# A change to a kernel

A Trainium2 kernel in raw Bass. Each change is traced through the code before it is run; then its result is given, and at the end why.

## The inputs

From the reference program:

~~~python
kernel_name = 'mk_lm_tower_d1_tok_ids1024_r4_aff61f'
~~~

The reference program's inputs, by name, type and shape:

~~~text
x: int32 [4, 1024]
L0_tok_weights: float32 [1026, 256]
L0_attn_w_attn: float32 [768, 256]
L0_attn_w_proj: float32 [256, 256]
L0_ffn_w1: float32 [1024, 256]
L0_ffn_b1: float32 [1024]
L0_ffn_w2: float32 [256, 1024]
L0_ffn_b2: float32 [256]
~~~

## The kernel

This version passes the check below. Parts that the changes do not touch are left out, as marked.

~~~python
from contextlib import ExitStack
import concourse.bass as bass
from concourse import mybir
ALU = mybir.AluOpType
ACT = mybir.ActivationFunctionType
AX = mybir.AxisListType
BF16 = mybir.dt.bfloat16
F32 = mybir.dt.float32
I32 = mybir.dt.int32
U32 = mybir.dt.uint32
P = 128
PAD_IDX = 1.0
SEP_ID = 4.0
HEADS = 16
SLOT = 32
RG = P // SLOT
LN_EPS = 1e-5
QMAX = 127.0
MIN_RANGE = 1e-6
MIN_MEAN = 1e-8
ROUND = 12582912.0
MASKED = -1e30
NO_CAP = 1e9
def lm_tower_kernel(nc, tokens, table, w_attn, w_proj, w1, b1, w2, b2, out):
    B, T = tokens.shape
    C = table.shape[1]
    D = C // HEADS
    DV = D + 1
    HID = w1.shape[0]
    NT = T // P
    KC = C // P
    HC = HID // P
    PR = SLOT // D
    G4 = HEADS // RG
    HALF = P // 4 // 2
    RLAST = P - SLOT
    TAIL = T - P
    GT = 256
    NG = T // GT
    OWN = (1, 4)
    LAG = 4
    SHARED = [t for t in range(1, NT) if t not in OWN]
    assert (P, KC, G4, RG, B) == (128, 2, 4, 4, 4)
    with ExitStack() as ctx:
        def sb(name, shape, dt):
            return ctx.enter_context(nc.sbuf_tensor(name, shape, dt))
        def sem(name):
            return ctx.enter_context(nc.semaphore(name))
        h = sb("h", [P, B, NT, C], F32)
        zqT = sb("zqT", [P, KC, B * T], BF16)
        w1T = sb("w1T", [P, KC, HID], BF16)
        w2T = sb("w2T", [P, HC, C], BF16)
        gq = sb("gq", [P, NG, HC, GT], BF16)
        identf = sb("identf", [P, P], F32)
        identb = sb("identb", [P, P], BF16)
        ones3 = sb("ones3", [SLOT, P], BF16)
        b1T = sb("b1T", [P, HC], F32)
        b1s = sb("b1s", [P, HC], F32)
        b2p = sb("b2p", [SLOT, C], BF16)
        sc = sb("sc", [P, 32], F32)
        gm = sb("gm", [P, B * HC], F32)
        gbuf = sb("gbuf", [P, B, HC, T], F32)
        arena = gbuf[:, :, :, :].rearrange("p b c t -> p (b c t)")
        zf = arena[:, (B - 1) * HC * T:].rearrange("p (k n) -> p k n", k=KC)
        side = sb("side", [P, T + 384], F32)
        gqf = gq[:, :, :, :].rearrange("p i c n -> p (i c n)").bitcast(F32)
        zqf = zqT[:, :, :].rearrange("p k n -> p (k n)").bitcast(F32)
        areas = {"arena": arena[:, :(B - 1) * HC * T], "z": arena[:, (B - 1) * HC * T:], "side": side[:, :],
                 "gq": gqf, "zqT": zqf}
        top = {n: 0 for n in areas}
        def carve(words, dt=F32, area="arena"):
            a = areas[area][:, top[area]:top[area] + words]
            top[area] += words
            assert top[area] <= areas[area].shape[1], area
            return a if dt == F32 else a.bitcast(dt)
        wa = carve(3 * KC * C, area="z").rearrange("p (o c) -> p o c", c=C)
# ... lines 77 to 87 left out
        iota = carve(T, area="side")
# ... lines 89 to 107 left out
        nrow = carve(B * 2 * C).rearrange("p (b i c) -> p b i c", b=B, i=2)
        derow = carve(2 * B * 2 * HEADS).rearrange("p (i b u h) -> p i b u h", i=2, b=B, u=2)
        blockmask = carve(KC * HEADS).rearrange("p (k h) -> p k h", k=KC)
        sel127 = carve(HEADS)
        batchsel = carve(P)[0:B, :]
        cap = carve(1)
        jcol = carve(1)
        decol = carve(2)
        halves = carve(B * NT, area="side")
        causal = carve(P // 2, BF16)
        bd = carve(B * KC * 2 * HEADS).rearrange("p (b k i h) -> p b k i h", b=B, k=KC, i=2)
        gtab = osb.rearrange("p b n d -> p (b n d)")[:, 0:B * C].rearrange("p (b c) -> p b c", b=B)
        spare = carve(1, area="side")
        rowsel = carve(B, area="side")
        rowsc = carve(B, area="side")
        mcount = carve(TAIL, area="gq")
        den = carve(TAIL, area="gq")
        rtab = carve(TAIL, area="gq")
        stats = carve(B * NT * 6, area="side").rearrange("p (n s) -> p n s", s=6)
        mv = carve(B * NT * 2, area="side").rearrange("p (n s) -> p n s", s=2)
        rstd = carve(B * NT)
        nbias = carve(B * NT)
        z, added = (prob[:, n].rearrange("p h k -> p (h k)").rearrange("p (i b c) -> p i b c", i=2, b=B)
                    for n in range(2))
        zm = carve(NT)
        b2f = carve(C, area="gq")[0:3, :]
        b2r = carve(C, area="gq")[0:3, :]
        b2h = carve(3 * C // 2, BF16, area="gq")[0:3, :].rearrange("p (i c) -> p i c", i=3)
        b2s = carve(2 * C)[0:3, :].rearrange("p (i c) -> p i c", i=2)
        ones = carve(P)
        wsum = carve(4)
        b1r = carve(P)[0:HC, :]
        used = arena[:, (B - 1) * HC * T:]
        keys = used[:, 0:NT * G4 * P].rearrange("p (t n) -> p t n", t=NT)
        vals = used[:, NT * G4 * P:NT * (G4 * P + HEADS * DV)].rearrange("p (t n) -> p t n", t=NT)
        assert NT * (G4 * P + HEADS * DV) <= top["z"] - HC * C // 2
        probblk = prob[:, 0].rearrange("p (r g) k -> p r g k", r=RG)
        qblk, hblk = qT[:, 0, 0:KC * P], qT[:, 1, 0:C]
        kblk, vblk = carve(G4 * P), carve(HEADS * DV)
        xblk, xblkT = xh[:, 0, :], xhT[:, :, 0:P]
        yblk, yblkT = xh[:, 1, :], xhT[:, :, P:2 * P]
# ... lines 149 to 153 left out
        ps = ctx.enter_context(nc.psum_tensor("ps", [P, 8, 512], F32))
        ATT_SC, ATT_INV, EXP_SC, OUT_SC = 0, 2, 4, 5
        W_MAX, W_ALL, W_SC, W_INV = 6, 8, 10, 12
        Z_MAX, Z_ALL, Z_SC, Z_INV, S1 = 14, 15, 16, 17, 18
        G_MAX, G_ALL, G_SC, G_INV, S2 = 19, 20, 21, 22, 23
        RMAGIC, MARK = 24, 25
        def col(i, n=1):
            return sc[:, i:i + n]
        s_x, s_wa, s_wp, s_row, s_w1, s_w2, s_b1, s_b2, s_fill = [
            sem(n) for n in ("s_x", "s_wa", "s_wp", "s_row", "s_w1", "s_w2", "s_b1", "s_b2", "s_fill")]
        s_const = sem("s_const")
        s_poolc = sem("s_poolc")
        s_iota = sem("s_iota")
        s_dch = sem("s_dch")
        s_pch = sem("s_pch")
# ... lines 169 to 181 left out
        s_ln1 = sem("s_ln1")
# ... lines 183 to 214 left out
        s_R = sem("s_R")
        s_tail = sem("s_tail")
        s_added = sem("s_added")
# ... lines 218 to 230 left out
        s_zq = sem("s_zq")
        s_h1 = sem("s_h1")
        s_gelu = sem("s_gelu")
        s_gred = sem("s_gred")
        s_gmax = sem("s_gmax")
        s_gall = sem("s_gall")
        s_s2 = sem("s_s2")
        s_gr = sem("s_gr")
        s_gq = sem("s_gq")
        s_o = sem("s_o")
        s_fin = sem("s_fin")
        s_out = sem("s_out")
        s_b2p = sem("s_b2p")
        s_nb = sem("s_nb")
        s_Bones, s_Bidx, s_Bemb, s_Bmv, s_Bvar, s_Brstd, s_Bxh, s_BxT, s_BxTe, s_Bqkv, s_Bkv = [
            sem(n) for n in ("s_Bones", "s_Bidx", "s_Bemb", "s_Bmv", "s_Bvar", "s_Brstd", "s_Bxh", "s_BxT",
                             "s_BxTe", "s_Bqkv", "s_Bkv")]
        s_Bst, s_BS, s_Bsub, s_Bexp, s_BT, s_BTe, s_BO, s_BOe = [
            sem(n) for n in ("s_Bst", "s_BS", "s_Bsub", "s_Bexp", "s_BT", "s_BTe", "s_BO", "s_BOe")]
        s_By, s_ByT, s_ByTe, s_Bpr, s_Bh, s_Bd = [
            sem(n) for n in ("s_By", "s_ByT", "s_ByTe", "s_Bpr", "s_Bh", "s_Bd")]
        def standing_wait(eng, s, value):
            eng.compute_val(value)
            eng.wait_ge(s_nb, 1)
            eng.wait_ge(s, value)
        def head(r, g):
            return RG * PR * (g // PR) + PR * r + g % PR
        def jobbank(n):
            return 6 + n % 2 if n < 4 else 7
        def later_tiles(eng, begin, tile, end=None):
            eng.wait_ge(s_nb, 1)
            most = eng.value_load(nbi[0:1, B:B + 1], min_val=1, max_val=NT)
# ... lines 263 to 279 left out
        def key_blocks(eng, t, count, unit):
            with eng.Fori(0, t) as kb:
                unit(kb, eng.snap(count, min_val=0, max_val=B * NT * NT), False)
                eng.reg_add(count, count, 1)
            unit(t, eng.snap(count, min_val=0, max_val=B * NT * NT), True)
            eng.reg_add(count, count, 1)
        block = ctx.enter_context(nc.Block())
        @block.sync
        def _(sp):
            sp.dma_start(xs, tokens).then_inc(s_x, 16)
            sp.dma_start(wa, w_attn.rearrange("(o p) c -> p o c", p=P)).then_inc(s_wa, 16)
            sp.dma_start(b1r, b1.rearrange("(c p) -> c p", p=P)).then_inc(s_b1, 16)
            sp.dma_start(wp, w_proj.rearrange("(o p) c -> p o c", p=P)).then_inc(s_wp, 16)
            sp.dma_start(w1row, table[1:2, :].broadcast_to([P, C])).then_inc(s_row, 16)
            for b in range(B):
                sp.wait_ge(s_emb[b], 16)
            sp.dma_start(w1f.rearrange("p (o c) -> p o c", c=C),
                         w1.rearrange("(o p) c -> p o c", p=P)).then_inc(s_w1, 16)
            sp.dma_start(w2f.rearrange("p (o c) -> p o c", c=HID),
                         w2.rearrange("(o p) c -> p o c", p=P)).then_inc(s_w2, 16)
            sp.dma_start(b2f, b2.rearrange("(a c) -> a c", a=1).broadcast_to([3, C])).then_inc(s_b2, 16)
            sp.wait_ge(s_row, 16)
            for b in range(B):
                sp.dma_start(h[:, b, 1:, :], w1row.unsqueeze(1).broadcast_to([P, NT - 1, C])).then_inc(s_fill, 16)
            for n in range(B * NG):
                sp.wait_ge(s_fin, n + 1)
                b, t0 = n // NG, GT // P * (n % NG)
                sp.dma_start(out[b, t0 * P:t0 * P + GT, :].rearrange("(t p) c -> p t c", p=P),
                             h[:, b, t0:t0 + GT // P, :]).then_inc(s_out, 16)
            sp.wait_ge(s_out, 16 * B * NG)
        @block.gpsimd
        def _(pool):
            chain = [0]
            def link(ins):
                chain[0] += 1
                ins.then_inc(s_pch, 1)
                pool.wait_ge(s_pch, chain[0])
            g = nc.gpsimd
            g.iota(iota[:, 0:P], [[1, P]], base=0, channel_multiplier=0,
                   allow_small_or_imprecise_dtypes=True).then_inc(s_iota, 1)
            link(g.memset(identf[:, :], 0.0))
            g.affine_select(identf[:, :], identf[:, :], [[-1, P]], ALU.not_equal, 1.0, base=0,
                            channel_multiplier=1).then_inc(s_const, 1)
            pool.wait_ge(s_const, 1)
            g.tensor_copy(identb[:, :], identf[:, :]).then_inc(s_const, 1)
            g.memset(ones, 1.0).then_inc(s_const, 1)
            g.memset(vx.rearrange("p b h d -> p (b h) d")[:, :, D:DV], 1.0).then_inc(s_const, 1)
            link(g.memset(halves, -0.5))
            pool.wait_ge(s_idx, 1)
            for b in range(B):
                g.indirect_dma_start(h[:, b, 0, :], None, table,
                                     bass.IndirectOffsetOnAxis(ap=idx[:, b:b + 1], axis=0)).then_inc(s_emb[b], 16)
            g.iota(iota[:, P:T], [[1, T - P]], base=P, channel_multiplier=0,
                   allow_small_or_imprecise_dtypes=True).then_inc(s_iota, 1)
            link(g.memset(batchsel, 1.0))
            link(g.affine_select(batchsel, batchsel, [[1, P]], ALU.is_ge, 0.0, base=0, channel_multiplier=-SLOT))
            g.affine_select(batchsel, batchsel, [[-1, P]], ALU.is_ge, 0.0, base=SLOT - 1,
                            channel_multiplier=SLOT).then_inc(s_const, 1)
            link(g.memset(causal, 0.0))
            g.affine_select(causal, causal, [[-1, P]], ALU.is_ge, MASKED, base=0,
# ... lines 340 to 343 left out
            g.affine_select(blockmask, blockmask, [[-P, KC], [D, HEADS]], ALU.is_ge, 0.0, base=D - 1,
                            channel_multiplier=-1).then_inc(s_poolc, 1)
            link(g.memset(sel127, 0.0))
            g.affine_select(sel127, sel127, [[0, HEADS]], ALU.not_equal, 1.0, base=-(P - 1),
                            channel_multiplier=1).then_inc(s_poolc, 1)
            link(g.memset(rowsel, 1.0))
            link(g.affine_select(rowsel, rowsel, [[-SLOT, B]], ALU.is_ge, 0.0, base=0, channel_multiplier=1))
            g.affine_select(rowsel, rowsel, [[SLOT, B]], ALU.is_ge, 0.0, base=SLOT - 1,
                            channel_multiplier=-1).then_inc(s_poolc, 1)
            link(g.memset(cap, NO_CAP))
            for q in range(4):
                g.memset(cap[SLOT * q:SLOT * q + HEADS, :], 1.0).then_inc(s_poolc, 1)
            pool.wait_ge(s_poolc, 7)
            g.memset(ones3[:, :], 1.0).then_inc(s_poolc, 1)
            pool.wait_ge(s_ln1, 1)
            link(g.tensor_scalar(rstd[:, 0:B], mv[:, 0:B, 1], LN_EPS, None, ALU.add))
            g.tensor_tensor(rstd[:, 0:B], rstd[:, 0:B], halves[:, 0:B], ALU.pow).then_inc(s_rstd1, 1)
            pool.wait_ge(s_wmax, 1)
            g.partition_all_reduce(col(W_ALL, 2), col(W_MAX, 2), P, bass.bass_isa.ReduceOp.max).then_inc(s_wsc, 1)
            pool.wait_ge(s_wsc, 2)
            pool.wait_ge(s_w1, 16)
            link(g.tensor_scalar(w1f, w1f, col(W_INV), ROUND, ALU.mult, ALU.add))
            g.tensor_scalar(w1q.rearrange("p o c -> p (o c)"), w1f, -ROUND, 1.0, ALU.add,
                            ALU.mult).then_inc(s_w1q, 1)
            pool.wait_ge(s_w2, 16)
            link(g.tensor_scalar(w2f, w2f, col(W_INV + 1), ROUND, ALU.mult, ALU.add))
            g.tensor_scalar(w2q.rearrange("p o c -> p (o c)"), w2f, -ROUND, 1.0, ALU.add,
                            ALU.mult).then_inc(s_w2q, 1)
            def begin():
                pool.wait_ge(s_idx, 2)
                pool.wait_ge(s_jobev, 12)
                g.memset(vals.rearrange("p t n -> p (t n)"), 1.0).then_inc(s_Bones, 1)
            def tile(b, t, n, count):
                standing_wait(pool, s_Bh, n + 1)
                g.tensor_copy(idxblk, idx[:, bass.ds(t * B + b, 1)]).then_inc(s_Bidx, 1)
                standing_wait(pool, s_Bidx, n + 1)
                g.indirect_dma_start(hblk, None, table,
                                     bass.IndirectOffsetOnAxis(ap=idxblk, axis=0)).then_inc(s_Bemb, 16)
                standing_wait(pool, s_Bmv, n + 1)
                g.tensor_scalar(brstd, bmv[:, 1:2], LN_EPS, None, ALU.add).then_inc(s_Bvar, 1)
                standing_wait(pool, s_Bvar, n + 1)
                g.tensor_tensor(brstd, brstd, halves[:, 0:1], ALU.pow).then_inc(s_Brstd, 1)
            later_tiles(pool, begin, tile)
            def deviation(t):
                pool.wait_ge(s_mv, t + 1)
                link(g.tensor_scalar(rstd[:, B * t:B * t + B], mv[:, B * t:B * t + B, 1], LN_EPS, None, ALU.add))
                g.tensor_tensor(rstd[:, B * t:B * t + B], rstd[:, B * t:B * t + B], halves[:, 0:B],
                                ALU.pow).then_inc(s_rstd, 1)
            deviation(0)
            pool.wait_ge(s_fill, 16 * B)
            for t in range(1, NT):
                if t == 2:
                    deviation(1)
                if t in SHARED:
                    pool.wait_ge(s_added, SHARED.index(t) + 1)
                    g.tensor_tensor(h[:, :, t, :], h[:, :, t, :], added[:, t % 2], ALU.add).then_inc(s_ht, 1)
                if t > 2:
                    deviation(t - 1)
            deviation(NT - 1)
            pool.wait_ge(s_zmax, 1)
            g.partition_all_reduce(col(Z_ALL), col(Z_MAX), P, bass.bass_isa.ReduceOp.max).then_inc(s_zall, 1)
            pool.wait_ge(s_s1, 1)
            for b in range(1, B):
                link(g.tensor_scalar(zf[:, :, T * b:T * b + T], zf[:, :, T * b:T * b + T], col(Z_INV), ROUND,
                                     ALU.mult, ALU.add))
                g.tensor_scalar(zqT[:, :, T * b:T * b + T], zf[:, :, T * b:T * b + T], -ROUND, 1.0, ALU.add,
                                ALU.mult).then_inc(s_zq, 1)
            pool.wait_ge(s_gmax, 1)
            g.partition_all_reduce(col(G_ALL), col(G_MAX), P, bass.bass_isa.ReduceOp.max).then_inc(s_gall, 1)
        @block.scalar
        def _(act):
            a = nc.scalar
            def job(n, dst):
                act.wait_ge(s_job, n + 1)
                src = ps[:, jobbank(n), :].bitcast(BF16)[:, 0:512]
                a.copy(dst, src.rearrange("p (k n) -> p k n", k=KC)).then_inc(s_jobev, 1)
            for n in range(2):
                job(n, wqkT[:, :, n, :])
            job(2, wvT)
            act.wait_ge(s_xhT, 1)
            a.copy(xhT, ps[:, 0:2, :]).then_inc(s_xhTev, 1)
            job(3, wpT)
# ... lines 426 to 438 left out
            def numerators(b):
                for i in range(2):
                    act.wait_ge(s_sub, 2 * b + i + 1)
                    pb = prob[:, b % 2].rearrange("p (j i e) k -> p i j (e k)", j=KC, i=2)[:, i]
                    a.activation(pb, pb, ACT.Exp, scale=col(EXP_SC)).then_inc(s_exp, 1)
            def layers(n):
                i = n % 4
                job(n, w1T[:, :, 256 * i:256 * i + 256] if n < 8 else w2T[:, 2 * i:2 * i + 2, :])
# ... lines 447 to 477 left out
                def unit(kb, u, diagonal):
                    standing_wait(act, s_BO, u + 1)
                    a.copy(kblk, keys[:, bass.ds(kb, 1), :].rearrange("p t n -> p (t n)")).then_inc(s_Bst, 1)
                    a.copy(vblk, vals[:, bass.ds(kb, 1), :].rearrange("p t n -> p (t n)")).then_inc(s_Bst, 1)
                    standing_wait(act, s_Bsub, u + 1)
                    pb = prob[:, 0].rearrange("p h k -> p (h k)")
                    a.activation(pb, pb, ACT.Exp, scale=col(EXP_SC)).then_inc(s_Bexp, 1)
                    a.activation(alpha, alpha, ACT.Exp, scale=col(EXP_SC)).then_inc(s_Bexp, 1)
# ... lines 486 to 492 left out
            def normalise(t):
                act.wait_ge(s_nbias, t + 1)
                if t >= 2:
                    act.wait_ge(s_zT, t - 1)
                for b in range(B):
                    n = B * t + b
                    a.activation(z[:, t % 2, b, :], h[:, b, t, :], ACT.Identity, bias=nbias[:, n:n + 1],
                                 scale=rstd[:, n:n + 1]).then_inc(s_z, 1)
            def turned(t):
                act.wait_ge(s_zT, t + 1)
                a.copy(zf.rearrange("p k (b t n) -> p t (k b) n", b=B, t=NT)[:, t],
                       ps[:, 4 + 2 * (t % 2):6 + 2 * (t % 2), :].rearrange("p k (b n) -> p (k b) n",
                                                                           b=B)).then_inc(s_zf, 1)
            def fetch(t):
                act.wait_ge(s_tail, t)
                n = SHARED.index(t)
                if n >= 2:
                    act.wait_ge(s_ht, n - 1)
                a.copy(added[:, t % 2],
                       ps[:, 2 * (t % 2):2 * (t % 2) + 2, :].rearrange("p k (i c) -> p (k i) c", i=2)).then_inc(s_added, 1)
            normalise(0)
            fetch(2)
            turned(0)
            fetch(3)
            for t in range(1, NT):
                normalise(t)
                if t + 3 in SHARED:
                    fetch(t + 3)
                if t > 1:
                    turned(t - 1)
            turned(NT - 1)
            a.activation(spare, identf[:, 0:1], ACT.Gelu)
            act.wait_ge(s_s1, 1)
            zv = zf[:, :, 0:512]
            a.activation(zv, zv, ACT.Identity, bias=col(RMAGIC), scale=col(Z_INV)).then_inc(s_zr, 1)
            act.wait_ge(s_s1, 2)
            for n in range(B * HC):
                b, c = n // HC, n % HC
                act.wait_ge(s_h1, n + 1)
                a.activation(gbuf[:, b, c, :].rearrange("p (u n) -> p u n", u=2),
                             ps[:, 2 * (n % 4):2 * (n % 4) + 2, :], ACT.Gelu,
                             bias=b1s[:, c:c + 1], scale=col(S1)).then_inc(s_gelu, 1)
            act.wait_ge(s_s2, 1)
            for i in range(NG):
                gv = gbuf[:, 0, 0:HC // 2 if i == 0 else HC, GT * i:GT * i + GT]
                a.activation(gv, gv, ACT.Identity, bias=col(RMAGIC), scale=col(G_INV)).then_inc(s_gr, 1)
            with act.Fori(1, B) as b:
                for i in range(NG):
                    gv = gbuf[:, bass.ds(b, 1), :, GT * i:GT * i + GT].rearrange("p b c n -> p (b c) n")
                    a.activation(gv, gv, ACT.Identity, bias=col(RMAGIC), scale=col(G_INV)).then_inc(s_gr, 1)
        @block.vector
        def _(dve):
            v = nc.vector
            chain = [0]
            def link(ins):
                chain[0] += 1
                ins.then_inc(s_dch, 1)
                dve.wait_ge(s_dch, chain[0])
            def nextwait(ins):
                chain[0] += 1
                ins.then_inc(s_dch, 1)
                return chain[0]
            def positions(xf, notpad, valid, sepj, lastsep, pos, n, iotas):
                link(v.tensor_copy(xf, xs[:, 0:n]))
                dve.wait_ge(s_iota, iotas)
                nextwait(v.tensor_scalar(notpad, xf, PAD_IDX, None, ALU.not_equal))
                link(v.scalar_tensor_tensor(sepj, xf, SEP_ID, iota[0:B, 0:n], ALU.is_equal, ALU.mult))
                link(v.tensor_tensor_scan(valid, notpad, notpad, 1.0, ALU.mult, ALU.mult))
                link(v.tensor_tensor_scan(lastsep, sepj, sepj, 0.0, ALU.max, ALU.max))
                link(v.scalar_tensor_tensor(pos, iota[0:B, 0:n], 1.0, lastsep, ALU.add, ALU.subtract))
                return v.tensor_tensor(pos, pos, valid, ALU.mult)
            nextwait(v.memset(col(RMAGIC), ROUND))
            dve.wait_ge(s_x, 16)
            positions(fx, fnot, fvalid, fsep, fnot, fx, P, 1).then_inc(s_pos, 1)
            dve.wait_ge(s_posT, 1)
            v.tensor_scalar(idx[:, 0:B], ps[:, 4, 0:B], 1.0, None, ALU.add).then_inc(s_idx, 1)
            nextwait(v.tensor_copy(b1T[:, :], ps[:, 4, 256:256 + HC]))
            dve.wait_ge(s_wa, 16)
# ... lines 571 to 573 left out
            v.tensor_reduce(wsum[:, 1:2], wp.rearrange("p o c -> p (o c)"), AX.X, ALU.add,
                            apply_absolute_value=True).then_inc(s_wsum, 1)
            dve.wait_ge(s_wtot, 1)
            nextwait(v.tensor_scalar(col(ATT_SC), ps[:, 5, 0:1], 1.0 / (3 * C * C), MIN_MEAN, ALU.mult, ALU.max))
# ... lines 578 to 582 left out
            def rounded(w, q, i):
                wf, qf = (m.rearrange("p o c -> p (o c)") for m in (w, q))
                link(v.tensor_scalar(wf, wf, col(ATT_INV + i), ROUND, ALU.mult, ALU.add))
                link(v.tensor_scalar(wf, wf, ROUND, 2.0, ALU.subtract, ALU.min))
                v.tensor_scalar(qf, wf, -2.0, None, ALU.max).then_inc(s_wq, 1)
            rounded(wa, waq, 0)
            for b in range(B):
# ... lines 590 to 592 left out
            for b in range(B):
                last = v.bn_aggr(mv[:, b, :], stats[:, b, :])
                if b < B - 1:
                    nextwait(last)
            last.then_inc(s_ln1, 1)
            rounded(wp, wpq, 1)
            dve.wait_ge(s_rstd1, 1)
            dve.wait_ge(s_dch, chain[0])
            dve.wait_ge(s_ln1, 1)
            for b in range(B):
                v.tensor_scalar(xh[:, b, :], h[:, b, 0, :], mv[:, b, 0:1], rstd[:, b:b + 1], ALU.subtract,
                                ALU.mult).then_inc(s_xh, 1)
            dve.wait_ge(s_poolc, 8)
            nextwait(v.tensor_scalar(pairsel[:, 0:1], cap, 1.0, None, ALU.is_equal))
            v.tensor_scalar(pairsel[:, 1:2], cap, 1.0, None, ALU.not_equal).then_inc(s_pairsel, 1)
            dve.wait_ge(s_w1, 16)
            nextwait(v.tensor_reduce(col(W_MAX), w1f, AX.X, ALU.max, apply_absolute_value=True))
            dve.wait_ge(s_w2, 16)
            v.tensor_reduce(col(W_MAX + 1), w2f, AX.X, ALU.max, apply_absolute_value=True).then_inc(s_wmax, 1)
            dve.wait_ge(s_wsc, 1)
            link(v.tensor_scalar(col(W_SC, 2), col(W_ALL, 2), MIN_RANGE, 1.0 / QMAX, ALU.max, ALU.mult))
            v.reciprocal(col(W_INV, 2), col(W_SC, 2)).then_inc(s_wsc, 1)
            nextwait(positions(xf, notpad, valid, sepj, lastsep, pos, T, 2))
            link(v.tensor_reduce(bat[:, 0:1], valid, AX.X, ALU.add))
            link(v.tensor_scalar(bat[:, 1:2], bat[:, 0:1], 1.0 / P, -(P - 1.0) / (2 * P), ALU.mult, ALU.add))
            link(v.tensor_scalar(bat[:, 1:2], bat[:, 1:2], ROUND, ROUND, ALU.add, ALU.subtract))
            link(v.tensor_scalar(bat[:, 2:3], bat[:, 1:2], 1.0, float(NT), ALU.add, ALU.min))
            v.tensor_scalar(bat[:, 3:4], bat[:, 2:3], float(P), -1.0, ALU.mult, ALU.add).then_inc(s_bat, 1)
            def scores(b, i):
                r = slice(2 * i, 2 * i + 2)
                dve.wait_ge(s_S, 2 * b + i + 1)
                link(v.tensor_reduce(smax[:, b, r], ps[:, r, :].rearrange("p r (g k) -> p r g k", g=G4), AX.X,
                                     ALU.max))
                if b >= 2 and i == 0:
                    dve.wait_ge(s_T, RG * (b - 1))
                v.tensor_tensor(prob[:, b % 2].rearrange("p (j r e) k -> p r j e k", j=KC, r=RG)[:, r],
                                ps[:, r, :].rearrange("p r (j e k) -> p r j e k", j=KC, e=PR),
                                smax[:, b, r].rearrange("p r (j e) -> p r j e", j=KC).unsqueeze(4)
                                .broadcast_to([P, 2, KC, PR, P]),
                                ALU.subtract).then_inc(s_sub, 1)
            def normed(b):
                dve.wait_ge(s_Ot, b + 1)
                o = ps[:, 6, :].rearrange("p (h s) -> p h s", s=SLOT)
                link(v.reciprocal(rden[:, b], o[:, :, D]))
                v.tensor_tensor(y[:, b, :].rearrange("p (h d) -> p h d", d=D), o[:, :, 0:D],
                                rden[:, b].unsqueeze(2).broadcast_to([P, HEADS, D]), ALU.mult).then_inc(s_y, 1)
                q = slice(RLAST, P)
                nextwait(v.tensor_copy(nrow[q, b, 0, :].rearrange("p (h d) -> p h d", d=D), o[q, :, 0:D]))
                v.tensor_copy(derow[q, 0, b], o[q, :, D].unsqueeze(1).broadcast_to([SLOT, 2, HEADS])).then_inc(s_Oev, 1)
            def fetched(b):
                dve.wait_ge(s_O, b + 1)
                v.tensor_copy(oT, ps[:, 6, :]).then_inc(s_oT, 1)
                q = slice(RLAST, P)
                pd = prob[q, b % 2, :, P - 1]
                nextwait(v.tensor_tensor(nrow[q, b, 1, :].rearrange("p (h d) -> p h d", d=D), vx[q, b, :, 0:D],
                                         pd.unsqueeze(2).broadcast_to([SLOT, HEADS, D]), ALU.mult))
                nextwait(v.tensor_copy(derow[q, 1, b], pd.unsqueeze(1).broadcast_to([SLOT, 2, HEADS])))
            for i in range(2):
                scores(0, i)
# ... lines 652 to 655 left out
            for b in range(B):
                fetched(b)
                if b + 2 < B:
                    scores(b + 2, 0)
                normed(b)
                if b == B - 1:
                    dve.wait_ge(s_batT, 1)
                    nextwait(v.tensor_copy(jcol, ps[:, 3, 64:65]))
                    nextwait(v.tensor_copy(nbi[0:1, 0:B], ps[0:1, 3, 128:128 + B]))
                    v.tensor_reduce(nbi[0:1, B:B + 1], ps[0:1, 3, 128:128 + B], AX.X, ALU.max).then_inc(s_nb, 1)
                    dve.wait_ge(s_dch, chain[0])
                    dve.wait_ge(s_iota, 2)
                    link(v.tensor_scalar(mcount, iota[:, P:T], jcol, 0.0, ALU.subtract, ALU.max))
                    dve.wait_ge(s_poolc, 8)
                    nextwait(v.tensor_scalar(rowsc, rowsel, col(OUT_SC), None, ALU.mult))
                if b + 2 < B:
                    scores(b + 2, 1)
            dve.wait_ge(s_b2, 16)
            link(v.tensor_copy(b2h[:, 0], b2f))
            link(v.tensor_tensor(b2r, b2f, b2h[:, 0], ALU.subtract))
            link(v.tensor_copy(b2h[:, 1], b2r))
            link(v.tensor_tensor(b2r, b2r, b2h[:, 1], ALU.subtract))
            link(v.tensor_copy(b2h[:, 2], b2r))
            link(v.tensor_scalar(b2s[:, 0], b2h[:, 0], identf[0:3, 0:1], None, ALU.mult))
            link(v.scalar_tensor_tensor(b2s[:, 1], b2h[:, 1], identf[0:3, 1:2], b2s[:, 0], ALU.mult, ALU.add))
            v.scalar_tensor_tensor(b2p[0:3, :], b2h[:, 2], identf[0:3, 2:3], b2s[:, 1], ALU.mult,
                                   ALU.add).then_inc(s_b2p, 1)
            def aggregate(t):
                dve.wait_ge(s_dch, chain[0])
                for b in range(B):
                    ins = v.bn_aggr(mv[:, B * t + b, :], stats[:, B * t + b, :])
                    if b < B - 1:
                        nextwait(ins)
                ins.then_inc(s_mv, 1)
            for b in range(B):
                dve.wait_ge(s_pr, b // 2 + 1)
                v.scalar_tensor_tensor(h[:, b, 0, :], ps[:, 4 + b // 2, C * (b % 2):C * (b % 2) + C],
                                       col(OUT_SC), h[:, b, 0, :], ALU.mult, ALU.add).then_inc(s_h2, 1)
            def banks(x):
                return x.rearrange("p (j r e d) -> p r j e d", j=KC, r=RG, e=PR)
            def pairs(x, n):
                return x.rearrange("p (j e) -> p j e", j=KC).unsqueeze(3).broadcast_to([x.shape[0], KC, PR, n])
            def tile(b, t, n, count):
                def done(ins):
                    ins.then_inc(s_Bd, 1)
                    dve.reg_add(dreg, dreg, 1)
                    standing_wait(dve, s_Bd, dve.snap(dreg, min_val=1, max_val=1 << 20))
# ... lines 703 to 706 left out
                standing_wait(dve, s_Brstd, n + 1)
                v.tensor_scalar(xblk, hblk, bmv[:, 0:1], brstd, ALU.subtract, ALU.mult).then_inc(s_Bxh, 1)
                done(v.memset(mrun, MASKED))
                done(v.memset(oacc.rearrange("p n d -> p (n d)"), 0.0))
                def unit(kb, u, diagonal):
# ... lines 712 to 716 left out
                    v.tensor_tensor(prob[:, 0],
                                    ps[:, 0:4, :].rearrange("p r (g k) -> p (r g) k", g=G4),
                                    mnew.unsqueeze(2).broadcast_to([P, HEADS, P]), ALU.subtract).then_inc(s_Bsub, 1)
                    standing_wait(dve, s_BT, u + 1)
                    v.tensor_copy(probT.rearrange("p r g q -> p (r g q)"),
# ... lines 722 to 751 left out
                hv = h[:, bass.ds(b, 1), bass.ds(t, 1), :].rearrange("p b t c -> p (b t c)")
                v.scalar_tensor_tensor(hv, ps[:, 2, 0:C], col(OUT_SC), hv, ALU.mult, ALU.add).then_inc(s_Bh, 1)
            dve.wait_ge(s_h2, B)
            dve.wait_ge(s_fill, 16 * B)
            v.memset(col(MARK), 0.0).then_inc(s_Bh, 1)
            dreg = dve.alloc_register("dreg")
            def begin():
                dve.wait_ge(s_posT, 2)
                v.tensor_scalar(idx[:, B:], ps[:, 4, B:B * NT], 1.0, None, ALU.add).then_inc(s_idx, 1)
                dve.reg_mov(dreg, 0)
                dve.sem_inc(s_BOe, 1)
            def end():
                v.memset(col(MARK + 1), 0.0).then_inc(s_rows, 1)
                dve.wait_ge(s_Bcols, 2)
            later_tiles(dve, begin, tile, end)
            def stat(t):
                for b in range(B):
                    nextwait(v.bn_stats(stats[:, B * t + b, :], h[:, b, t, :]))
                aggregate(t)
            dve.wait_ge(s_cols, 1)
            for b in range(B):
                v.tensor_tensor(bd[:, b],
                                ps[:, 2, 64 * b:64 * b + 64].rearrange("p (k i h) -> p k i h", k=KC, i=2),
                                blockmask.unsqueeze(2).broadcast_to([P, KC, 2, HEADS]), ALU.mult).then_inc(s_bd, 1)
            dve.wait_ge(s_cols, 2)
            link(v.tensor_copy(decol, ps[:, 3, 0:2]))
            link(v.tensor_scalar(den, mcount, decol[:, 1:2], decol[:, 0:1], ALU.mult, ALU.add))
            def table(t0, t1):
                n = slice(P * (t0 - 1), P * (t1 - 1))
                link(v.reciprocal(den[:, n], den[:, n]))
                v.scalar_tensor_tensor(rtab[:, n], mcount[:, n], cap, den[:, n], ALU.min, ALU.mult).then_inc(s_R, 1)
            table(1, 2)
            def bias(t):
                dve.wait_ge(s_rstd, t + 1)
                dve.wait_ge(s_mv, t + 1)
                v.scalar_tensor_tensor(nbias[:, B * t:B * t + B], mv[:, B * t:B * t + B, 0], -1.0,
                                       rstd[:, B * t:B * t + B], ALU.mult, ALU.mult).then_inc(s_nbias, 1)
            def largest(t):
                dve.wait_ge(s_zf, t + 1)
                nextwait(v.tensor_reduce(zm[:, t:t + 1], zf.rearrange("p k (b t n) -> p t (k b) n", b=B, t=NT)[:, t],
                                         AX.XY, ALU.max, apply_absolute_value=True))
# ... lines 793 to 827 left out
            dve.wait_ge(s_s1, 1)
            v.tensor_scalar(b1s[:, :], b1T[:, :], col(S1), None, ALU.mult).then_inc(s_s1, 1)
            zv = zf[:, :, 512:T]
            link(v.tensor_scalar(zv, zv, col(Z_INV), ROUND, ALU.mult, ALU.add))
            v.tensor_scalar(zqT[:, :, 512:T], zv, ROUND, None, ALU.subtract).then_inc(s_zq0, 1)
            dve.wait_ge(s_zr, 1)
            v.tensor_scalar(zqT[:, :, 0:512], zf[:, :, 0:512], ROUND, None, ALU.subtract).then_inc(s_zq0, 1)
            with dve.Fori(0, B) as b:
                for c in range(HC):
                    dve.wait_ge(s_gelu, b * HC + (c + 1))
                    v.tensor_reduce(gm[:, bass.ds(b * HC + c, 1)],
                                    gbuf[:, bass.ds(b, 1), c, :].rearrange("p b n -> p (b n)"), AX.X, ALU.max,
                                    apply_absolute_value=True).then_inc(s_gred, 1)
            dve.wait_ge(s_gred, B * HC)
            v.tensor_reduce(col(G_MAX), gm[:, :], AX.X, ALU.max).then_inc(s_gmax, 1)
            dve.wait_ge(s_gall, 1)
            link(v.tensor_scalar(col(G_SC), col(G_ALL), MIN_RANGE, 1.0 / QMAX, ALU.max, ALU.mult))
            link(v.tensor_tensor(col(S2), col(G_SC), col(W_SC + 1), ALU.mult))
            v.reciprocal(col(G_INV), col(G_SC)).then_inc(s_s2, 1)
            dve.wait_ge(s_s2, 1)
            def final(n, b, i):
                dve.wait_ge(s_o, n + 1)
                hv = h[:, bass.ds(b, 1), 2 * i:2 * i + 2, :].rearrange("p b t c -> p (b t c)")
                v.scalar_tensor_tensor(hv, ps[:, i, :], col(S2), hv, ALU.mult, ALU.add).then_inc(s_fin, 1)
            def ints(n, b, i, first):
                dve.wait_ge(s_gr, n + 1)
                if not first:
                    dve.wait_ge(s_o, n - (NG - 1))
                v.tensor_scalar(gq[:, i], gbuf[:, bass.ds(b, 1), :, GT * i:GT * i + GT]
                                .rearrange("p b c n -> p (b c) n"), ROUND, None, ALU.subtract).then_inc(s_gq, 1)
            gv = gbuf[:, 0, HC // 2:HC, 0:GT]
            link(v.tensor_scalar(gv, gv, col(G_INV), ROUND, ALU.mult, ALU.add))
            v.tensor_scalar(gq[:, 0, HC // 2:HC], gv, ROUND, None, ALU.subtract).then_inc(s_gq, 1)
            dve.wait_ge(s_gr, 1)
            v.tensor_scalar(gq[:, 0, 0:HC // 2], gbuf[:, 0, 0:HC // 2, 0:GT], ROUND, None,
                            ALU.subtract).then_inc(s_gq, 1)
            for i in range(1, NG):
                ints(i, 0, i, True)
                if i >= 2:
                    final(i - 2, 0, i - 2)
# ... lines 868 to 877 left out
        def _(pe):
            m = nc.tensor
            def job(n, srcs):
                if n == 4:
                    pe.wait_ge(s_vev, 2)
                elif n > 4:
                    pe.wait_ge(s_jobev, n)
                elif n >= 2:
                    pe.wait_ge(s_jobev, n - 1)
                bank = ps[:, jobbank(n), :].bitcast(BF16)
                for i, s in enumerate(srcs):
                    last = m.transpose(bank[:, P * i:P * i + P], s, identb[:, :])
                last.then_inc(s_job, 1)
            def turned(x, t):
                return m.matmul(ps[:, 4, B * t:B * t + B], x, identf[0:B, 0:B], start=True, stop=True)
# ... lines 893 to 898 left out
            pe.wait_ge(s_wsum, 1)
            m.matmul(ps[:, 5, 0:2], ones, wsum[:, 0:2], start=True, stop=True).then_inc(s_wtot, 1)
            pe.wait_ge(s_wq, 1)
            for s in range(3):
# ... lines 903 to 917 left out
            def scores(b, i):
                if b == 0:
                    pe.wait_ge(s_qkev, KC + KC * PR)
                    pe.wait_ge(s_const, 6)
                else:
                    pe.wait_ge(s_sub, 2 * b + i - 1)
                for r in range(2 * i, 2 * i + 2):
                    m.matmul(ps[:, r, :].rearrange("p (g k) -> p g k", g=G4), identb[:, :],
                             causal.unsqueeze(1).broadcast_to([P, G4, P]), start=True, stop=False,
                             skip_group_check=True)
                for j in range(KC):
                    for r in range(2 * i, 2 * i + 2):
                        q = slice(SLOT * r, SLOT * r + SLOT)
                        last = m.matmul(ps[:, r, PR * P * j:PR * P * (j + 1)], qT[q, j, P * b:P * b + P],
                                        kT[q, b, j].rearrange("p e k -> p (e k)"), start=False, stop=(j == KC - 1),
                                        skip_group_check=True)
                last.then_inc(s_S, 1)
            def turn(b):
                for r in range(RG):
                    n = RG * b + r
                    if r % 2 == 0:
                        pe.wait_ge(s_exp, 2 * b + r // 2 + 1)
                    if n >= 2:
                        pe.wait_ge(s_Tev, n - 1)
                    for g in range(G4):
                        last = m.transpose(ps[:, 5 - r % 2, P * g:P * g + P], prob[:, b % 2, head(r, g), :],
                                           identf[:, :])
                    last.then_inc(s_T, 1)
# ... lines 946 to 959 left out
            def outputs(b):
                pe.wait_ge(s_oT, b + 1)
                for g in range(G4):
                    last = m.transpose(ps[:, 6, P * g:P * g + P], oT[:, P * g:P * g + P], identf[:, :])
                last.then_inc(s_Ot, 1)
            def sums(b):
                q = slice(RLAST, P)
                for k in range(KC):
                    for i in range(2):
                        c = 64 * b + 32 * k + 16 * i
                        last = m.matmul(ps[:, 2, c:c + HEADS], nrow[q, b, i, P * k:P * k + P], sel127[q, :],
                                        start=True, stop=True)
                return last
            def shares():
                q = slice(RLAST, P)
                for i in range(2):
                    last = m.matmul(ps[:, 3, i:i + 1], derow[q, i].rearrange("p b u h -> p (b u h)"), sel127[q, 0:1],
                                    start=True, stop=True)
                return last
            def layers(n):
                i = n % 4
                if n < 8:
                    pe.wait_ge(s_w1q, 1)
                    job(n, [w1q[:, 2 * i + o, P * k:P * k + P] for k in range(KC) for o in range(2)])
                else:
                    pe.wait_ge(s_w2q, 1)
                    job(n, [w2q[:, o, P * (2 * i + k):P * (2 * i + k) + P] for k in range(2) for o in range(KC)])
# ... lines 987 to 998 left out
            for b in range(B):
# ... lines 1000 to 1002 left out
                if b == B - 1:
                    pe.wait_ge(s_sub, 2 * B)
                    pe.wait_ge(s_poolc, 2)
                    pe.wait_ge(s_bat, 1)
                    m.matmul(ps[:, 3, 64:65], batchsel, bat[:, 3:4], start=True, stop=True)
                    m.matmul(ps[0:1, 3, 128:128 + B], bat[:, 2:3], identf[0:B, 0:B], start=True,
                             stop=True).then_inc(s_batT, 1)
                    pe.wait_ge(s_Oev, B - 1)
                    sums(0)
# ... lines 1012 to 1087 left out
            def columns():
                pe.wait_ge(s_rows, 1)
                for b in range(B):
                    last = sums(b)
                last.then_inc(s_Bcols, 1)
                shares().then_inc(s_Bcols, 1)
            def begin():
                pe.wait_ge(s_Bh, 1)
                for t in range(1, NT):
                    last = turned(pos[:, P * t:P * t + P], t)
                last.then_inc(s_posT, 1)
                pe.sem_inc(s_BO, 1)
# ... lines 1100 to 1109 left out
            def later(t):
                pe.wait_ge(s_R, t // 2 + 1)
                if t - 2 in SHARED:
                    pe.wait_ge(s_added, SHARED.index(t - 2) + 1)
                elif t > 2:
                    pe.wait_ge(s_own, OWN.index(t - 2) + 1)
                for i in range(2):
                    pe.wait_ge(s_Gev, 2 * i + 2)
                    last = m.matmul(ps[:, 2 * (t % 2) + i, :], rtab[:, P * (t - 1):P * t],
                                    gtab[:, 2 * i:2 * i + 2, :].rearrange("p b c -> p (b c)"), start=True, stop=True)
                last.then_inc(s_tail, 1)
            def zturn(t):
                pe.wait_ge(s_z, B * t + B)
                if t >= 2:
                    pe.wait_ge(s_zf, t - 1)
                for k in range(KC):
                    for b in range(B):
                        last = m.transpose(ps[:, 4 + 2 * (t % 2) + k, P * b:P * b + P],
                                           z[:, t % 2, b, P * k:P * k + P], identf[:, :])
                last.then_inc(s_zT, 1)
# ... lines 1130 to 1136 left out
            for t in range(NT - 3, NT):
                zturn(t)
            def hidden(b, c, first):
                if not first:
                    pe.wait_ge(s_gelu, b * HC + (c - 3))
                for k in range(KC):
                    for u in range(2):
                        last = m.matmul(ps[:, 2 * (c % 4) + u, :], w1T[:, k, P * c:P * c + P],
                                        zqT[:, k, bass.ds(b * T + 512 * u, 512)],
                                        start=(k == 0), stop=(k == KC - 1))
                last.then_inc(s_h1, 1)
            pe.wait_ge(s_zq0, 2)
            for c in range(HC):
                hidden(0, c, c < 4)
            with pe.Fori(1, B) as b:
                pe.wait_ge(s_zq, b)
                for c in range(HC):
                    hidden(b, c, False)
            pe.wait_ge(s_b2p, 1)
            def second(n, i, first):
                pe.wait_ge(s_gq, n + 2)
                if not first:
                    pe.wait_ge(s_fin, n - (NG - 1))
                for j in range(GT // P):
                    o = ps[:, i, C * j:C * j + C]
                    for c in range(HC):
                        m.matmul(o, gq[:, i, c, P * j:P * j + P], w2T[:, c, :], start=(c == 0), stop=False)
                    last = m.matmul(o, ones3[0:3, :], b2p[0:3, :], start=False, stop=True)
                last.then_inc(s_o, 1)
            pe.wait_ge(s_gelu, B * HC)
            for i in range(NG):
                second(i, i, True)
            with pe.Fori(1, B) as b:
                for i in range(NG):
                    second(b * NG + i, i, False)
_INS = ["x", "L0_tok_weights", "L0_attn_w_attn", "L0_attn_w_proj", "L0_ffn_w1", "L0_ffn_b1", "L0_ffn_w2",
        "L0_ffn_b2"]
def kernel(**inputs):
    import numpy as _np
    import concourse.bacc as _bacc
# ... lines 1177 to 1180 left out
    for name in _INS:
        a = _np.ascontiguousarray(inputs[name])
        arrays[f"in_{name}_dram"] = a
        args.append(nc.dram_tensor(f"in_{name}_dram", a.shape, _mybir.dt.from_np(a.dtype), kind="ExternalInput").ap())
    shape = (*inputs["x"].shape, inputs["L0_tok_weights"].shape[1])
    args.append(nc.dram_tensor("out_0_dram", shape, _mybir.dt.float32, kind="ExternalOutput").ap())
# ... lines 1187 to 1190 left out
~~~

## The check

Each version is built for the chip and then run in the instruction-level simulator with its race detector on. The run must end, and the outputs must be finite and agree with the reference within bounds. A version can fail by a data race, a semaphore race, a deadlock, NaN or inf, wrong values, a read of memory that it has not written, or a refusal by the build. The simulator fills memory that was never written with NaN and refuses most reads of bytes that still belong to an earlier tile.

## Change 1, to the kernel above

~~~diff
--- before.py
+++ after.py
@@ -32,7 +32,6 @@
     HC = HID // P
     PR = SLOT // D
     G4 = HEADS // RG
-    HALF = P // 4 // 2
     RLAST = P - SLOT
     TAIL = T - P
     GT = 256
@@ -53,10 +52,8 @@
         gq = sb("gq", [P, NG, HC, GT], BF16)
         identf = sb("identf", [P, P], F32)
         identb = sb("identb", [P, P], BF16)
-        ones3 = sb("ones3", [SLOT, P], BF16)
         b1T = sb("b1T", [P, HC], F32)
         b1s = sb("b1s", [P, HC], F32)
-        b2p = sb("b2p", [SLOT, C], BF16)
         sc = sb("sc", [P, 32], F32)
         gm = sb("gm", [P, B * HC], F32)
         gbuf = sb("gbuf", [P, B, HC, T], F32)
@@ -117,6 +114,7 @@
         causal = carve(P // 2, BF16)
         bd = carve(B * KC * 2 * HEADS).rearrange("p (b k i h) -> p b k i h", b=B, k=KC, i=2)
         gtab = osb.rearrange("p b n d -> p (b n d)")[:, 0:B * C].rearrange("p (b c) -> p b c", b=B)
+        b2row, b2s = iota[:, 0:C], iota[:, C:2 * C]
         spare = carve(1, area="side")
         rowsel = carve(B, area="side")
         rowsc = carve(B, area="side")
@@ -130,10 +128,6 @@
         z, added = (prob[:, n].rearrange("p h k -> p (h k)").rearrange("p (i b c) -> p i b c", i=2, b=B)
                     for n in range(2))
         zm = carve(NT)
-        b2f = carve(C, area="gq")[0:3, :]
-        b2r = carve(C, area="gq")[0:3, :]
-        b2h = carve(3 * C // 2, BF16, area="gq")[0:3, :].rearrange("p (i c) -> p i c", i=3)
-        b2s = carve(2 * C)[0:3, :].rearrange("p (i c) -> p i c", i=2)
         ones = carve(P)
         wsum = carve(4)
         b1r = carve(P)[0:HC, :]
@@ -240,7 +234,9 @@
         s_o = sem("s_o")
         s_fin = sem("s_fin")
         s_out = sem("s_out")
-        s_b2p = sem("s_b2p")
+        s_hb = sem("s_hb")
+        s_b2s = sem("s_b2s")
+        s_grp = sem("s_grp")
         s_nb = sem("s_nb")
         s_Bones, s_Bidx, s_Bemb, s_Bmv, s_Bvar, s_Brstd, s_Bxh, s_BxT, s_BxTe, s_Bqkv, s_Bkv = [
             sem(n) for n in ("s_Bones", "s_Bidx", "s_Bemb", "s_Bmv", "s_Bvar", "s_Brstd", "s_Bxh", "s_BxT",
@@ -297,10 +293,11 @@
                          w1.rearrange("(o p) c -> p o c", p=P)).then_inc(s_w1, 16)
             sp.dma_start(w2f.rearrange("p (o c) -> p o c", c=HID),
                          w2.rearrange("(o p) c -> p o c", p=P)).then_inc(s_w2, 16)
-            sp.dma_start(b2f, b2.rearrange("(a c) -> a c", a=1).broadcast_to([3, C])).then_inc(s_b2, 16)
             sp.wait_ge(s_row, 16)
             for b in range(B):
                 sp.dma_start(h[:, b, 1:, :], w1row.unsqueeze(1).broadcast_to([P, NT - 1, C])).then_inc(s_fill, 16)
+            sp.wait_ge(s_R, 4)
+            sp.dma_start(b2row, b2.rearrange("(a c) -> a c", a=1).broadcast_to([P, C])).then_inc(s_b2, 16)
             for n in range(B * NG):
                 sp.wait_ge(s_fin, n + 1)
                 b, t0 = n // NG, GT // P * (n % NG)
@@ -354,7 +351,6 @@
             for q in range(4):
                 g.memset(cap[SLOT * q:SLOT * q + HEADS, :], 1.0).then_inc(s_poolc, 1)
             pool.wait_ge(s_poolc, 7)
-            g.memset(ones3[:, :], 1.0).then_inc(s_poolc, 1)
             pool.wait_ge(s_ln1, 1)
             link(g.tensor_scalar(rstd[:, 0:B], mv[:, 0:B, 1], LN_EPS, None, ALU.add))
             g.tensor_tensor(rstd[:, 0:B], rstd[:, 0:B], halves[:, 0:B], ALU.pow).then_inc(s_rstd1, 1)
@@ -410,6 +406,17 @@
                                 ALU.mult).then_inc(s_zq, 1)
             pool.wait_ge(s_gmax, 1)
             g.partition_all_reduce(col(G_ALL), col(G_MAX), P, bass.bass_isa.ReduceOp.max).then_inc(s_gall, 1)
+            pool.wait_ge(s_b2, 16)
+            pool.wait_ge(s_s2, 1)
+            g.tensor_scalar(b2s, b2row, col(S2), None, ALU.mult).then_inc(s_b2s, 1)
+            pool.wait_ge(s_b2s, 1)
+            for b in range(B):
+                if b:
+                    gv = gbuf[:, b, :, GT * (NG - 1):T]
+                    g.tensor_scalar(gv, gv, col(G_INV), ROUND, ALU.mult, ALU.add).then_inc(s_grp, 1)
+                for i in range(NG):
+                    hv = h[:, b, 2 * i:2 * i + 2, :]
+                    g.tensor_tensor(hv, hv, b2s.unsqueeze(1).broadcast_to([P, 2, C]), ALU.add).then_inc(s_hb, 1)
         @block.scalar
         def _(act):
             a = nc.scalar
@@ -509,7 +516,8 @@
                 if n >= 2:
                     act.wait_ge(s_ht, n - 1)
                 a.copy(added[:, t % 2],
-                       ps[:, 2 * (t % 2):2 * (t % 2) + 2, :].rearrange("p k (i c) -> p (k i) c", i=2)).then_inc(s_added, 1)
+                       ps[:, 2 * (t % 2):2 * (t % 2) + 2, :].rearrange("p k (i c) -> p (k i) c",
+                                                                       i=2)).then_inc(s_added, 1)
             normalise(0)
             fetch(2)
             turned(0)
@@ -537,7 +545,7 @@
                 gv = gbuf[:, 0, 0:HC // 2 if i == 0 else HC, GT * i:GT * i + GT]
                 a.activation(gv, gv, ACT.Identity, bias=col(RMAGIC), scale=col(G_INV)).then_inc(s_gr, 1)
             with act.Fori(1, B) as b:
-                for i in range(NG):
+                for i in range(NG - 1):
                     gv = gbuf[:, bass.ds(b, 1), :, GT * i:GT * i + GT].rearrange("p b c n -> p (b c) n")
                     a.activation(gv, gv, ACT.Identity, bias=col(RMAGIC), scale=col(G_INV)).then_inc(s_gr, 1)
         @block.vector
@@ -602,7 +610,7 @@
             for b in range(B):
                 v.tensor_scalar(xh[:, b, :], h[:, b, 0, :], mv[:, b, 0:1], rstd[:, b:b + 1], ALU.subtract,
                                 ALU.mult).then_inc(s_xh, 1)
-            dve.wait_ge(s_poolc, 8)
+            dve.wait_ge(s_poolc, 7)
             nextwait(v.tensor_scalar(pairsel[:, 0:1], cap, 1.0, None, ALU.is_equal))
             v.tensor_scalar(pairsel[:, 1:2], cap, 1.0, None, ALU.not_equal).then_inc(s_pairsel, 1)
             dve.wait_ge(s_w1, 16)
@@ -666,20 +674,10 @@
                     dve.wait_ge(s_dch, chain[0])
                     dve.wait_ge(s_iota, 2)
                     link(v.tensor_scalar(mcount, iota[:, P:T], jcol, 0.0, ALU.subtract, ALU.max))
-                    dve.wait_ge(s_poolc, 8)
+                    dve.wait_ge(s_poolc, 7)
                     nextwait(v.tensor_scalar(rowsc, rowsel, col(OUT_SC), None, ALU.mult))
                 if b + 2 < B:
                     scores(b + 2, 1)
-            dve.wait_ge(s_b2, 16)
-            link(v.tensor_copy(b2h[:, 0], b2f))
-            link(v.tensor_tensor(b2r, b2f, b2h[:, 0], ALU.subtract))
-            link(v.tensor_copy(b2h[:, 1], b2r))
-            link(v.tensor_tensor(b2r, b2r, b2h[:, 1], ALU.subtract))
-            link(v.tensor_copy(b2h[:, 2], b2r))
-            link(v.tensor_scalar(b2s[:, 0], b2h[:, 0], identf[0:3, 0:1], None, ALU.mult))
-            link(v.scalar_tensor_tensor(b2s[:, 1], b2h[:, 1], identf[0:3, 1:2], b2s[:, 0], ALU.mult, ALU.add))
-            v.scalar_tensor_tensor(b2p[0:3, :], b2h[:, 2], identf[0:3, 2:3], b2s[:, 1], ALU.mult,
-                                   ALU.add).then_inc(s_b2p, 1)
             def aggregate(t):
                 dve.wait_ge(s_dch, chain[0])
                 for b in range(B):
@@ -847,10 +845,16 @@
             dve.wait_ge(s_s2, 1)
             def final(n, b, i):
                 dve.wait_ge(s_o, n + 1)
+                dve.wait_ge(s_hb, n + 1)
                 hv = h[:, bass.ds(b, 1), 2 * i:2 * i + 2, :].rearrange("p b t c -> p (b t c)")
                 v.scalar_tensor_tensor(hv, ps[:, i, :], col(S2), hv, ALU.mult, ALU.add).then_inc(s_fin, 1)
             def ints(n, b, i, first):
-                dve.wait_ge(s_gr, n + 1)
+                if first:
+                    dve.wait_ge(s_gr, n + 1)
+                elif i < NG - 1:
+                    dve.wait_ge(s_gr, b * (NG - 1) + (i + 2))
+                else:
+                    dve.wait_ge(s_grp, b)
                 if not first:
                     dve.wait_ge(s_o, n - (NG - 1))
                 v.tensor_scalar(gq[:, i], gbuf[:, bass.ds(b, 1), :, GT * i:GT * i + GT]
@@ -1152,7 +1156,6 @@
                 pe.wait_ge(s_zq, b)
                 for c in range(HC):
                     hidden(b, c, False)
-            pe.wait_ge(s_b2p, 1)
             def second(n, i, first):
                 pe.wait_ge(s_gq, n + 2)
                 if not first:
@@ -1160,8 +1163,8 @@
                 for j in range(GT // P):
                     o = ps[:, i, C * j:C * j + C]
                     for c in range(HC):
-                        m.matmul(o, gq[:, i, c, P * j:P * j + P], w2T[:, c, :], start=(c == 0), stop=False)
-                    last = m.matmul(o, ones3[0:3, :], b2p[0:3, :], start=False, stop=True)
+                        last = m.matmul(o, gq[:, i, c, P * j:P * j + P], w2T[:, c, :], start=(c == 0),
+                                        stop=(c == HC - 1))
                 last.then_inc(s_o, 1)
             pe.wait_ge(s_gelu, B * HC)
             for i in range(NG):
~~~

### Trace

1. Hunks in order.
   - `HALF`, `ones3` and `b2p` go.
   - `b2row, b2s = iota[:, 0:C], iota[:, C:2 * C]` are added as views.
   - The carves `b2f`, `b2r`, `b2h` (gq area) and the old `b2s` (arena) go, so `ones`, `wsum`, `b1r`, `kblk`, `vblk` move down by 512 words.
   - `s_b2p` is replaced by `s_hb`, `s_b2s`, `s_grp`.
   - SP: the b2 load moves behind the fills and `sp.wait_ge(s_R, 4)`.
   - Pool: the `ones3` memset goes; a tail block is added on `b2s`, `gbuf` and `h`.
   - ACT: a line is re-wrapped; the rounding loop becomes `range(NG - 1)`.
   - DVE: `s_poolc` waits go from 8 to 7; the b2 splitting block goes; `final` also waits on `s_hb`; `ints` has new wait values.
   - PE: the `s_b2p` wait and the bias matmul go; `stop` moves to the last `c`.

2. Shapes. `KC == 2` gives C = 256, HEADS 16 gives D = 16. The name and the `zqT` halves give T = 1024, so NT = 8, NG = 4. Eight jobs over `w1T` in 256-column pieces give HID = 1024, HC = 8. `iota` has 1024 words, so both new views (0:256, 256:512) fit.

3. Who still needs `iota` when b2 lands on it? Printed readers are all on DVE: the two `positions` calls, whose reads are under `link`, and `link(v.tensor_scalar(mcount, iota[:, P:T], ...))`. Each is followed by a `s_dch` wait before `table(1, 2)`. `table` increments `s_R`, and SP waits for it. The Pool writes of `iota` reach DVE through `dve.wait_ge(s_iota, 2)`. So write, read and overwrite are chained.

4. Does `s_R` reach 4? `later(t)` waits for `t // 2 + 1`, which is 4 at t = 6 and 7. `table(1, 2)` gives the first; the other calls are in left-out lines. PE already needs 4 for the passing version to end, so the value is reached, and `s_R` rests on DVE work that precedes the output stage.

5. Can SP's new wait close a cycle? The DMAs that early work needs (`s_x`, `s_wa`, `s_w1`, `s_w2`, `s_fill`) are issued before it. After it come only the b2 load and the output DMAs behind `s_fin`. DVE no longer waits for `s_b2`. No cycle.

6. Source and destination of the load: `b2` broadcast to `[P, C]`, the form already used for `w1row`. All 128 partitions of `b2row` are written before Pool's `pool.wait_ge(s_b2, 16)`, and 16 is the whole increment, which the Trainium skill requires before data may be taken as landed.

7. Pool's first new instruction reads `col(S2)` after `pool.wait_ge(s_s2, 1)`. DVE writes `S2` under `link`, then increments `s_s2` on the `G_INV` reciprocal. Both columns are therefore complete. `b2s` is then guarded by `pool.wait_ge(s_b2s, 1)`, so its readers see it. No operand is in PSUM, and Pool already uses these ops with a column scalar.

8. Is the arithmetic the same? Before: `(sum + b2) * S2 + h`, with b2 split in three bf16 rows. After: `h + b2 * S2`, then `sum * S2` added. Algebraically equal, differing in fp32 rounding only.

9. Does Pool's add on `h` meet another access? Older readers are ACT's `normalise`, DVE's first-block `xh` computation and DVE's statistics; older writers are the fills, the gathers, `s_ht` adds and DVE updates. `s_s2` follows DVE's `s_gred` wait, which follows all of `s_gelu`, whose ACT instructions follow `normalise` in its queue. Pool waited for `s_fill` itself. The new access is past all of them. Afterwards only `final` touches these rows, then the output DMA behind `s_fin`.

10. Count `s_hb`. Pool adds b by b, i by i, so increment number 4b + i + 1 belongs to (b, i). `final(n, b, i)` waits for n + 1: (0,0) waits for 1, (1,3) has n = 7 and waits for 8, (3,3) has n = 15 and waits for 16. All increments come from one queue in program order. Total 16.

11. Count `s_gr` after the shorter ACT loop. Batch 0 gives 4; batches 1 to 3 give 3 each, total 13. For `first`, i = 1..3 waits for 2..4. For b = 1, i = 0: 3 + 2 = 5, the fifth increment. For b = 2, i = 1: 6 + 3 = 9; the increments of b = 2 are 8, 9, 10, so 9 is i = 1. For b = 3, i = 2: 9 + 4 = 13. Exact.

12. For i = 3, `dve.wait_ge(s_grp, b)`: Pool increments at b = 1, 2, 3, so the values meet. A bare loop register as a wait value is already used in `pe.wait_ge(s_zq, b)`. The callers of `ints` for b above 0 are left out; the printed signature and `s_o, n - (NG - 1)` fit n = 4b + i.

13. Is the in-place rounding of `gbuf[:, b, :, 768:1024]` alone on its bytes? ACT now stops at i = 2, columns to 767. DVE's maximum over `gbuf` is finished before `s_gmax`. Pool computes `x * G_INV + ROUND`, as DVE does for half of batch 0. DVE then subtracts `ROUND`. Batch 3 lies over `zf`, but its readers ended before the Gelu writes, which `s_s2` follows.

14. Could Pool and DVE wait on each other? Pool's tail waits on nothing from DVE after `s_s2`; DVE waits on Pool only forward. Batch 0's adds come first and need no rounding. No loop.

15. `s_poolc`: printed increments are blockmask 1, sel127 1, rowsel 1, cap 4, total 7, and `ones3` was the eighth. With 7 both DVE waits are met, and they cover `cap` and `rowsel`.

16. The removed DVE block took its `s_b2` wait and eight links. Which earlier result relied on them? `rowsc`, tracked by `nextwait`. `aggregate` waits for `chain[0]`, and `link(v.tensor_copy(decol, ...))` comes before later tables; its reader is in left-out lines. DVE is strict FIFO per the Trainium skill, and `dve.wait_ge(s_h2, B)` waits on later DVE instructions. `col(OUT_SC)` dates from the weight stage.

17. PE without `s_b2p`: `gq` is covered by `s_gq`, `w2T` by `pe.wait_ge(s_gelu, B * HC)`, since ACT wrote `w2T` before Gelu. The group opens at c = 0 and stops at c = 7; j = 0 and j = 1 share a bank but run one after the other on disjoint columns, so clearing bits leaves finished data.

18. Moved carves: `ones`, `b1r`, `kblk`, `vblk` stay disjoint, used before Gelu reaches the arena. Removed names are not visible in any printed line; left-out lines cannot be checked for `HALF`.

19. Weighing. No step leaves an open fault. The riskiest new access is the b2 load over `iota`, closed by `sp.wait_ge(s_R, 4)` after DVE's linked reads; next is Pool's add on `h`, closed by `s_s2` before and `dve.wait_ge(s_hb, n + 1)` after. The forecast is that the version passes; the residue is the left-out callers.

Verdict before the run: it passes the check (chance of passing: 84 in 100).

### Result

The version passed the check.

## Why change 1 passed

A near version failed with a data race:

~~~text
RaceCondition: Serialization hazard (Pool instruction with Q7 core 0 writing SBUF partitions 32-47 then Pool instruction with Q7 core 2 writing SBUF partitions 32-47): the earlier instruction is Pool instruction #33 and engine Pool is only synchronized with Pool instructions through #31 when the current instruction issues; two Q7 cores both reading, or both writing, the same 16 SBUF partitions at the same time can corrupt data and hang the Pool engine (seen on trn2 hardware). Make the Pool engine wait for the earlier instruction's completion before it issues the current one.
Earlier instruction:
[cut]
~~~

From that version to this one:

~~~diff
--- before.py
+++ after.py
@@ -351,4 +351,5 @@
             for q in range(4):
                 g.memset(cap[SLOT * q:SLOT * q + HEADS, :], 1.0).then_inc(s_poolc, 1)
+            pool.wait_ge(s_poolc, 7)
             pool.wait_ge(s_ln1, 1)
             link(g.tensor_scalar(rstd[:, 0:B], mv[:, 0:B, 1], LN_EPS, None, ALU.add))
~~~

The rule comes from the message: two Q7 cores must not both write the same 16 partitions at once, and Pool must wait for the earlier instruction to complete. A settled fact adds that cores are counted from the operand's start partition. Consecutive Pool instructions are also no barrier between Q7 cores, as the Trainium skill's GPSIMD page states.

The easiest place to break is the end of the Pool constants. `g.memset(cap[SLOT * q:SLOT * q + HEADS, :], 1.0)` writes 16 partitions from 0, 32, 64 and 96, so core 0 does each one. The next Pool compute instruction is now `link(g.tensor_scalar(rstd[:, 0:B], ...))` from partition 0, where core 2 owns 32-47. `pool.wait_ge(s_ln1, 1)` waits on DVE and says nothing about the memsets.

`pool.wait_ge(s_poolc, 7)` counts 1 + 1 + 1 + 4 increments, so all four memsets are complete. In the kernel before the change it also stood ahead of the `ones3` memset; with that gone, it looks idle.

The near version differs by that line alone and failed: core 0 on 32-47 in #33, then core 2 on 32-47, with Pool synchronized through #31. Likely #31 is `link(g.memset(cap, NO_CAP))`, #33 the q = 1 memset, and the later one the `rstd` instruction.

On a chip. No chip run of this version is shown, and a pass in the simulator leaves that open.

The trace in hindsight. The forecast was right, but the trace did not test Pool's own `pool.wait_ge(s_poolc, 7)`; step 15 used the count 7 only for the DVE waits. Steps 3, 4, 9 to 13 carried the forecast on the new reads and counts.

Step 2 is false: "Eight jobs over `w1T` in 256-column pieces". The index is `n % 4` with n below 8, and n = 0 to 3 are other jobs, so four jobs cover 4 x 256 = 1024 columns; HID = 1024 stands. Step 16 is false: "eight links". The removed block has seven, and its last instruction increments `s_b2p`. Step 13 is false in one detail, "as DVE does for half of batch 0": `gv = gbuf[:, 0, HC // 2:HC, 0:GT]` is half of the chunks in the first 256 columns only, and ACT rounds the rest of batch 0; the formula is the same.

Steps 4, 12, 16 and 18 rested partly on left-out lines; the pass settles these for the simulator only.

To carry over. When a Pool instruction is deleted, check whether the wait before it also orders earlier memsets that start at a nonzero partition against the next Pool instruction on the full 128 partitions, counting Q7 cores from each operand's start.
